# A change to a kernel

A Trainium2 kernel in raw Bass. Each change is traced through the code before it is run; then its result is given, and at the end why.

## The inputs

From the reference program:

~~~python
kernel_name = 'mk_macaron_d2_jaxref_r8_4b9b11'
~~~

The reference program's inputs, by name, type and shape:

~~~text
L0_attn_x: float32 [8, 512, 128]
L0_attn_ln1_g: float32 [128]
L0_attn_ln1_b: float32 [128]
L0_attn_ln2_g: float32 [128]
L0_attn_ln2_b: float32 [128]
L0_attn_Wq: float32 [128, 128]
L0_attn_bq: float32 [128]
L0_attn_Wk: float32 [128, 128]
L0_attn_bk: float32 [128]
L0_attn_Wv: float32 [128, 128]
L0_attn_bv: float32 [128]
L0_attn_Wi: float32 [128, 1]
L0_attn_bi: float32 [1]
L0_attn_Wf: float32 [128, 1]
L0_attn_bf: float32 [1]
L0_attn_Wo: float32 [128, 128]
L0_attn_bo: float32 [128]
L0_attn_W1: float32 [128, 384]
L0_attn_b1: float32 [384]
L0_attn_W2: float32 [384, 128]
L0_attn_b2: float32 [128]
L0_ffn_norm_w: float32 [128]
L0_ffn_w1: float32 [512, 128]
L0_ffn_w3: float32 [512, 128]
L0_ffn_w2: float32 [128, 512]
L0_ffn_gate_w: float32 [8, 128]
L0_ffn_a1: float32 [8, 16, 128]
L0_ffn_b1: float32 [8, 512, 16]
L0_ffn_a3: float32 [8, 16, 128]
L0_ffn_b3: float32 [8, 512, 16]
L0_ffn_a2: float32 [8, 16, 512]
L0_ffn_b2: float32 [8, 128, 16]
L1_attn_Wk: float32 [128, 128]
L1_attn_Wq: float32 [128, 128]
L1_attn_Wv: float32 [128, 128]
L1_attn_Wa: float32 [128, 128]
L1_attn_Wb: float32 [128, 128]
L1_ffn_centroids: float32 [8, 128]
L1_ffn_ln_g: float32 [8, 128]
L1_ffn_ln_b: float32 [8, 128]
L1_ffn_w1: float32 [8, 128, 512]
L1_ffn_b1: float32 [8, 512]
L1_ffn_w2: float32 [8, 512, 128]
L1_ffn_b2: float32 [8, 128]
~~~

## The kernel

This version passes the check below. Parts that the changes do not touch are left out, as marked.

~~~python
from contextlib import ExitStack
import numpy as np
import concourse.bass as bass
from concourse import mybir
F32 = mybir.dt.float32
F32R = mybir.dt.float32r
BF16 = mybir.dt.bfloat16
I32 = mybir.dt.int32
ALU = mybir.AluOpType
ACT = mybir.ActivationFunctionType
AX = mybir.AxisListType.X
P = 128
T = 4
S = P * T
NCH = 8
E = 8
R = 16
# ... lines 18 to 24 stand in the diff
NROWS = EXTRA + E * P
STAGES = [("l0f", 0), ("l0a", 0), ("l0f", 1), ("l1f", 0), ("l1a", 0), ("l1f", 1)]
class Sem:
    def __init__(self, sem, per_chunk=1):
        self.sem, self.k = sem, per_chunk
    def __call__(self, g, n=None, ago=0):
        v = g * self.k + ((self.k if n is None else n) - ago * self.k)
        return self.sem, (max(v, 0) if isinstance(v, int) else v)
class Item:
# ... lines 34 to 53 stand in the diff
            return ctx.enter_context(nc.sbuf_tensor(name, shape, dt))
        def sem(name, per_chunk=1):
            return Sem(ctx.enter_context(nc.semaphore(name)), per_chunk)
        def tok(ap):
            return ap.rearrange("p (t d) -> p t d", t=T)
        bank = [ctx.enter_context(nc.psum_tensor(f"bank{i}", [P, S], F32)) for i in range(8)]
        x = sb("x", [P, NCH * T, P])
# ... lines 61 to 67 left out
        vecs = sb("vecs", [P, 8]); bif = sb("bif", [P, 2]); wif = sb("wif", [P, 2])
        wi_b = sb("wi_b", [P, P]); wf_b = sb("wf_b", [P, P])
# ... lines 70 to 77 left out
        yn = [sb(f"yn{i}", [P, T, P]) for i in range(2)]
# ... lines 79 to 93 left out
        hT, gi, gf, go = tT, sil[0], sil[1], act_[0][0]
        iv, num, den, oaT = act_[0][1], act_[1][0], act_[1][1], gab[0][1]
        denc = sb("denc", [P, 2, T])
        z, h2, h2T = sb("z", [P, T, P]), sb("h2", [P, T, P]), gab[1][0]
        mpre, mlk, msq, moT = mT[0] + mT[1][:1], wT[0] + wT[1][:1], ua + ud[:1], oT
# ... lines 99 to 105 left out
        alpha = sb("alpha", [P, NCH * T])
        nxt = sb("nxt", [P, E])
        pos = sb("pos", [P, T, E]); slot = sb("slot", [P, T]); slot_i = [sb(f"slot_i{i}", [P, T], I32) for i in range(4)]
        slots = sb("slots", [P, NCH * T]); oh_all = sb("oh_all", [P, NCH * T, E]); shift = sb("shift", [P, E])
        moved = sb("moved", [P, NCH * T, E]); offs = sb("offs", [P, NCH * T]); out_rows = sb("out_rows", [P, NCH * T], I32)
# ... lines 111 to 139 left out
        loads = whole(
            ("wif", wif), ("wv", wv), ("wo", wo), ("wm1", wm1),
            ("bm1", bm1), ("wm2", wm2), ("wk_l1", wk_l1), ("wq_l1", wq_l1), ("wv_l1", wv_l1), ("waT", waT), ("wbT", wbT),
            ("cen", cen), ("lng", lng), ("lnb", lnb))
        loads += [(vecs[:, 0:7], d["vecs"]), (bif[:, :], d["bif"].to_broadcast([P, 2])),
                  (eb2b[:, :, :].rearrange("p e d -> p (e d)"), d["eb2"].to_broadcast([P, E * P]))]
        late_loads = whole(("e1", e1), ("e2", e2)) + [(eb1b[:, :, :].rearrange("p e f -> p (e f)"), d["eb1"].to_broadcast([P, E * J * P]))]
        late_loaded, ffn_loaded, weights_loaded, x0_loaded, x_loaded, x_stored = sem("late_loaded"), sem("ffn_loaded"), sem("weights_loaded"), sem("x0_loaded"), sem("x_loaded"), sem("x_stored")
        zeroed, constants = sem("zeroed"), sem("constants", 8 + 2 * E)
        prod_ready, prod_saved, scaled, spread, weight_high, weight_low = (
            sem("prod_ready"), sem("prod_saved"), sem("scaled"), sem("spread"), sem("weight_high"), sem("weight_low"))
        x_done, bn_done, stats_ready = sem("x_done"), sem("bn_done", 4), sem("stats_ready")
        scale_steps, normed, transposed = sem("scale_steps", 2), sem("normed"), sem("transposed")
# ... lines 153 to 162 left out
        hT_saved, gates_ready, gates_saved = sem("hT_saved"), sem("gates_ready", 4), sem("gates_saved", 3)
        scan_steps, oa_ready, oab_ready = sem("scan_steps", 3), sem("oa_ready"), sem("oab_ready")
        z_ready, bn2_done, stats2_ready, scale2_steps = sem("z_ready"), sem("bn2_done", 4), sem("stats2_ready"), sem("scale2_steps")
        normed2, h2T_ready, h2T_saved = sem("normed2"), sem("h2T_ready"), sem("h2T_saved")
        m_ready, m_saved, m_leaky, m_squared = sem("m_ready", 3), sem("m_saved", 3), sem("m_leaky", 3), sem("m_squared", 3)
        den_steps = sem("den_steps", 2)
        mo_ready, moT_saved, mback_ready, z_added = sem("mo_ready"), sem("moT_saved"), sem("mback_ready"), sem("z_added")
# ... lines 170 to 189 left out
        block = ctx.enter_context(nc.Block())
        STEPS = [(0, 0), (1, 0), (0, 1), (1, 1), (2, 0), (3, 0), (2, 1), (3, 1)]
        LAST = [STEPS.index((j, 1)) + 1 for j in range(J)]
# ... lines 193 to 203 stand in the diff
        def experts(eng, kept, n0, n3, *tiles):
            if n0 is None or isinstance(n0.c, int):
                return [expert_of(eng, t) if t is not None else None for t in tiles]
            at = (n0.p - 1) % 4
            if at == 0:
                kept[:] = window(eng, tab_e, n3.c, 7, E - 1)
            return [kept[at + {n3: 0, n0: 3}.get(t, 2)] for t in tiles]
        def before_stage(eng, stage):
            if stage in AFTER:
                eng.wait_ge(*ob_ready(NT * (STAGES[stage - 1][1] + 1), ago=1))
            else:
                eng.wait_ge(*x_done(NCH * stage, ago=1))
        def first_chunk(ch):
            return ch.stage == 0 and isinstance(ch.c, int) and ch.c == 0
        def xc(ch):
            return x[:, bass.ds(ch.c * T, T), :]
# ... lines 220 to 223 left out
        def _(sp):
# ... lines 225 to 229 left out
            for dst, src in loads:
                sp.dma_start(dst, src).then_inc(weights_loaded.sem, 16)
            sp.wait_ge(*constants(0))
            sp.dma_start(rows_in[EXTRA:, :].rearrange("(n p) d -> p n d", p=P), zeros8).then_inc(extra_zeroed.sem, 16)
            l0_stages = [n for n, (kind, _) in enumerate(STAGES) if kind == "l0f"]
            if l0_stages:
                sp.wait_ge(*x_done(NCH * l0_stages[-1] + NCH - 1))
            for dst, src in late_loads:
                sp.dma_start(dst, src).then_inc(late_loaded.sem, 16)
            for call in range(CALLS):
                sp.wait_ge(*ends_ready(call))
                for r in window(sp, pad_i, 0, E, EXTRA - P):
                    sp.dma_start(rows_in[bass.ds(r, P), :], zrow[:, :]).then_inc(padded.sem, 16)
                sp.wait_ge(*tabs_ready(call))
                sp.wait_ge(*padded(call))
                for i in range(4):
                    sp.wait_ge(*scattered[i](NCH // 4 * (call + 1), ago=1))
                if call == 0:
# ... lines 248 to 252 left out
                def store(t, b):
                    sp.wait_ge(*ob_ready(t + NT * call))
# ... lines 255 to 257 left out
                def step(t, b, r=None):
                    if not isinstance(t, int) or t + 4 < NT:
                        sp.wait_ge(*tile_T(t + NT * call))
                        load(t + 4, b, r)
                    if not isinstance(t, int) or t >= 3:
                        store(t - 3, (b + 1) % 4)
                for b in range(4):
                    step(b, b)
                with sp.Fori(0, NT // 4 - 2) as i:
                    starts = window(sp, tab_row, 4 * i + 8, 4, NROWS - P)
                    for b in range(4):
                        step(4 * i + (4 + b), b, starts[b])
                for t in range(NT - 4, NT + 3):
                    step(t, t % 4)
            o = out.rearrange("a s d -> (a s) d").rearrange("(n p) d -> p n d", p=P)
            with sp.Fori(0, NCH) as c:
                sp.wait_ge(*(arrived(c + NCH * (CALLS - 1)) if STAGES[-1][0] == "l1f" else x_done(c + NCH * (len(STAGES) - 1))))
                sp.dma_start(o[:, bass.ds(c * T, T), :], x[:, bass.ds(c * T, T), :]).then_inc(x_stored.sem, 16)
            sp.wait_ge(x_stored.sem, 16 * NCH)
        @block.tensor
        def _(pe):
            mm, tr = nc.tensor.matmul, nc.tensor.transpose
            def transpose4(dst, src):
                for t in range(T):
                    last = tr(bank[dst][:, t * P:(t + 1) * P], src(t), ident[:, :])
                return last
# ... lines 284 to 288 left out
            def products():
                pe.wait_ge(weights_loaded.sem, 16 * len(loads))
                mm(bank[0][:, 0:P], waT[:, :], wk_l1[:, :], start=True, stop=True).then_inc(prod_ready.sem, 1)
                mm(bank[1][:, 0:P], wv_l1[:, :], wbT[:, :], start=True, stop=True).then_inc(prod_ready.sem, 1)
# ... lines 293 to 299 stand in the diff
                        return
                    (j, s), g, p = STEPS[k - 1], main.g, main.p
                    f = slice(j * P, (j + 1) * P)
# ... lines 303 to 306 left out
                    for i, (h, base, lora, ready, read) in enumerate(((BH1, w1s, b1s, h1_ready, silu_done),
# ... lines 308 to 318 left out
                def down(j):
                    if main is None:
                        return
                    g = main.g
                    if j == 0:
                        pe.wait_ge(*r_ready(g, ago=1))
                        pe.wait_ge(*x_done(main.gs, ago=1))
                    pe.wait_ge(*act_done(g, LAST[j]))
                    for s in range(2):
                        mm(bank[BV[s]][:, :], a2[:, j, :], act_[s][j % 2][:, :], start=j == 0, stop=j == J - 1)
                    pe.wait_ge(*summed(g, j + 1))
                    mm(bank[BOUT][:, :], w2[:, j, :], gsum[j % 2][:, :], start=j == 0, stop=False
                       ).then_inc(hidden_used.sem, 1)
# ... lines 332 to 342 left out
                def up(i):
# ... lines 344 to 359 left out
                if pre is not None:
                    pe.wait_ge(*normed(pre.gs))
                    pe.wait_ge(*u_masked(pre.g, ago=1))
                    transpose4(BMISC, lambda t: yn[pre.p][:, t, :]).then_inc(transposed.sem, 1)
# ... lines 364 to 377 left out
                down(0)
# ... lines 379 to 385 left out
                down(1)
                if pre is not None:
                    pe.wait_ge(*slot_w(pre.g))
                mask(2, lambda t: wts[:, t:t + 1].to_broadcast([P, P]))
# ... lines 390 to 397 stand in the diff
                    g = nrm.g
                    pe.wait_ge(*oa_ready(g))
                    pe.wait_ge(*m_saved(g, ago=2))
                    transpose4(5, lambda t: oaT[:, t * P:(t + 1) * P])
                    for t in range(T):
                        last = mm(bank[6][:, t:t + 1], den[0:1, t * P:(t + 1) * P], ones[0:1, 0:1], start=True, stop=True)
                    last.then_inc(oab_ready.sem, 1)
                if gat is not None:
                    pe.wait_ge(*hT_saved(gat.g))
                    pe.wait_ge(*gates_saved(gat.g, ago=1))
                    pe.wait_ge(*scan_steps(gat.g, 1, ago=1))
                    for b, w in ((1, wi_b), (2, wf_b), (3, wo), (0, wv)):
                        mm(bank[b][:, :], w[:, :], hT[gat.p][:, :], start=True, stop=True).then_inc(gates_ready.sem, 1)
                if up is not None:
                    pe.wait_ge(*normed2(up.g))
                    transpose4(7, lambda t: h2[:, t, :]).then_inc(h2T_ready.sem, 1)
                if dn is not None:
                    pe.wait_ge(*m_squared(dn.g))
                    pe.wait_ge(*x_done(dn.gs, ago=1))
# ... lines 417 to 422 stand in the diff
                    pe.wait_ge(*m_saved(g, ago=1))
                    pe.wait_ge(*z_ready((nrm or up).g))
                    for j in range(JM):
                        if j == 2:
                            pe.wait_ge(*m_saved(g, 1))
                        mm(bank[5 + j % 2][:, :], wm1[:, j * P:(j + 1) * P], h2T[:, :], start=True, stop=True
                           ).then_inc(m_ready.sem, 1)
# ... lines 430 to 442 stand in the diff
                    pe.wait_ge(*xnT_saved(g))
                    pe.wait_ge(*aff_saved(g, ago=1))
# ... lines 445 to 448 left out
                if pre is not None:
                    pe.wait_ge(*normed(pre.gs))
# ... lines 451 to 487 left out
            def l1_attn(nx, st, pre, main):
                def rows(n):
# ... lines 490 to 509 left out
                rows(0)
                if pre is not None:
                    pe.wait_ge(*normed(pre.gs))
                    pe.wait_ge(*v_saved(pre.g, ago=1))
                    transpose4(7, lambda t: yn[pre.p][:, t, :]).then_inc(transposed.sem, 1)
                rows(1)
                rows(2)
                rows(3)
# ... lines 518 to 520 left out
                rows(4)
# ... lines 522 to 524 left out
                        last = mm(bank[7][:, t * P:(t + 1) * P], yT[pre.p][:, t * P:(t + 1) * P], wuT[:, :],
                                  start=True, stop=True)
                    last.then_inc(v_ready.sem, 1)
# ... lines 528 to 538 stand in the diff
        @block.scalar
        def _(act):
            af = nc.scalar.activation
            act.wait_ge(ffn_loaded.sem, 16 * len(ffn_loads))
            for dst, w, f in SPLITS:
                af(dst[0], w[:, :], ACT.Copy, scale=f).then_inc(weight_high.sem, 1)
# ... lines 545 to 552 stand in the diff
                act.wait_ge(prod_ready.sem, 3)
                af(gmat[:, :], bank[2][:, 0:P], ACT.Copy).then_inc(prod_saved.sem, 1)
            def l0_ffn(st, pre, main, tail):
                def silu(k):
# ... lines 557 to 561 left out
                    af(sil[(k - 1) % 2][:, :], bank[BH1[STEPS[k - 1][0] % 2]][:, :], ACT.Silu).then_inc(silu_done.sem, 1)
                def mask(n, dst, **affine):
# ... lines 564 to 569 left out
                    af(dst[:, :], bank[BMISC][:, :], ACT.Copy, **affine).then_inc(maskT_saved.sem, 1)
                silu(1)
                silu(2)
                if tail is not None:
                    act.wait_ge(*out_ready(tail.g))
                    act.wait_ge(*back_ready(tail.g, ago=1))
                    af(oT[:, :], bank[BOUT][:, :], ACT.Copy).then_inc(outT_saved.sem, 1)
                if pre is not None:
                    act.wait_ge(*transposed(pre.gs))
                    act.wait_ge(*hidden_used(pre.g, ago=2))
                    af(tT[pre.p][:, :], bank[BMISC][:, :], ACT.Copy, scale=normw[:, 0:1])
                    af(ts[pre.p][0], bank[BMISC][:, :], ACT.Copy, scale=normw[:, 0:1]).then_inc(t_ready.sem, 1)
                silu(3)
                silu(4)
                if pre is not None:
                    act.wait_ge(*delta(pre.g))
                    act.wait_ge(*maskT_ready(pre.g, ago=1))
                    af(th[:, :], dlt[:, :], ACT.Tanh, scale=0.5).then_inc(tanh_done.sem, 1)
                    act.wait_ge(*tanh_done(pre.g))
                    af(wts[:, :], th[:, :], ACT.Copy, scale=-0.5, bias=0.5).then_inc(slot_w.sem, 1)
# ... lines 590 to 594 left out
                mask(3, wT[pre.p][1] if pre is not None else None, scale=-1.0, bias=1.0)
                silu(7)
                silu(8)
                if pre is not None:
                    g, p = pre.g, pre.p
                    act.wait_ge(*h3_ready(g, ago=2))
                    for i in range(2):
                        for k, (dst, src) in enumerate(((uas[p][i][0], ua[i]), (uds[p][i][0], ud[i]))):
                            act.wait_ge(*u_masked(g, 2 * i + k + 1))
                            af(dst, src[:, :], ACT.Copy).then_inc(u_high.sem, 1)
            def l0_attn(st, pre, gat, nrm, up, dn):
                if gat is not None:
                    g = gat.g
                    act.wait_ge(*oa_ready(g, ago=1))
                    for n, (b, dst, bias) in enumerate(((1, gi, bif[:, 0:1]), (2, gf, bif[:, 1:2]), (3, go, vecs[:, 5:6]))):
                        act.wait_ge(*gates_ready(g, n + 1))
                        af(dst[:, :], bank[b][:, :], ACT.Sigmoid, bias=bias).then_inc(gates_saved.sem, 1)
                if up is not None:
                    act.wait_ge(*h2T_ready(up.g))
                    af(h2T[:, :], bank[7][:, :], ACT.Identity, bias=vecs[:, 3:4], scale=vecs[:, 2:3]).then_inc(h2T_saved.sem, 1)
                if dn is not None:
# ... lines 616 to 632 stand in the diff
                        act.wait_ge(*m_leaky(g, j + 1))
                        af(msq[j][:, :], mlk[j][:, :], ACT.Square).then_inc(m_squared.sem, 1)
            def route(st, pre, srt):
                if pre is not None:
                    act.wait_ge(*transposed(pre.gs))
                    act.wait_ge(*aff_ready(pre.g, ago=2))
                    af(xnT[pre.p % 2][:, :], bank[6][:, :], ACT.Copy).then_inc(xnT_saved.sem, 1)
                if srt is not None:
                    act.wait_ge(*alpha_arg(srt.g))
                    act.wait_ge(*alpha_ready(srt.g, ago=1))
                    af(alt[:, :], ala[:, :], ACT.Tanh, scale=0.5).then_inc(alpha_tanh.sem, 1)
            def expert(n0, n1, n2, n3):
                e_n0, = experts(act, kept_act, n0, n3, n0)
                if n0 is not None:
# ... lines 647 to 649 left out
                    af(xlT[p][:, :], bank[4 + p][:, 0:P], ACT.Identity, bias=lnb[:, bass.ds(e, 1)], scale=lng[:, bass.ds(e, 1)]
                       ).then_inc(xlT_saved.sem, 1)
                if n2 is not None:
# ... lines 653 to 655 left out
                    af(hbT[p][:, :], bank[2 + p][:, :], ACT.Relu).then_inc(hbT_saved.sem, 1)
            def l1_attn(nx, st, pre, main):
                def rows(n):
# ... lines 659 to 661 left out
                    if n < T:
# ... lines 663 to 666 left out
                        af(pr_[k][:, :], bank[k][:, :], ACT.Exp, bias=nmx[:, k:k + 1], accum_out=rs[:, k:k + 1]
                           ).then_inc(exp_done.sem, 1)
                    if 1 <= n <= T:
# ... lines 670 to 672 left out
                        af(pT[k][:, :], bank[2 + k][:, :], ACT.Copy).then_inc(pT_saved.sem, 1)
                rows(0)
                if pre is not None:
                    act.wait_ge(*transposed(pre.gs))
                    act.wait_ge(*ao_ready(pre.g, ago=2))
                    af(yT[pre.p][:, :], bank[7][:, :], ACT.Copy).then_inc(yT_saved.sem, 1)
                rows(1)
                rows(2)
                rows(3)
                if pre is not None:
                    act.wait_ge(*zT_ready(pre.g))
                    af(zT[pre.p][:, :], bank[7][:, :], ACT.Copy).then_inc(zT_saved.sem, 1)
                rows(4)
                if pre is not None:
# ... lines 687 to 698 stand in the diff
        def _(dve):
            v = nc.vector
            bc = lambda ap: ap.unsqueeze(2).to_broadcast([P, T, E])
            def aggregate(g, halves, tmp, meanvar, done, ready, squares):
                even, odd = (lambda n: halves[:, :, n]), (lambda n: halves[:, :, 3 + n])
                dve.wait_ge(*done(g, 1))
                v.tensor_tensor(tmp[:, 0, :], even(1), odd(1), ALU.add)
                v.tensor_tensor(tmp[:, 1, :], even(1), odd(1), ALU.subtract)
                v.tensor_tensor(tmp[:, 2, :], even(2), odd(2), ALU.add).then_inc(done.sem, 1)
                dve.wait_ge(*done(g, 2))
                v.tensor_scalar(meanvar[:, :, 0], tmp[:, 0, :], 0.5, None, ALU.mult)
                v.scalar_tensor_tensor(tmp[:, 3, :], tmp[:, 1, :], 0.25, tmp[:, 1, :], ALU.mult, ALU.mult).then_inc(done.sem, 1)
                dve.wait_ge(*done(g, 3))
                v.scalar_tensor_tensor(meanvar[:, :, 1], tmp[:, 2, :], 1.0 / P, tmp[:, 3, :], ALU.mult, ALU.add
                                       ).then_inc(done.sem, 1)
                dve.wait_ge(*done(g, 4))
                for dst, f, c in squares:
                    last = v.tensor_scalar(dst, meanvar[:, :, 1], f, c, ALU.mult, ALU.add)
                last.then_inc(ready.sem, 1)
            def statistics(st, eps2, rows=(1, 3)):
                if st is None:
                    return
                if st.stage:
                    dve.wait_ge(*x_done(st.gs, ago=NCH))
                elif isinstance(st.c, int) and st.c == 1:
                    dve.wait_ge(x_loaded.sem, 16)
                v.memset(held[:, 0:1], 0.0)
                for t in range(T):
                    last = v.bn_stats(stats[:, t, :], xc(st)[:, t, :])
                last.then_inc(bn_done.sem, 1)
                p = st.p % 2
                aggregate(st.gs, stats, part, mv[p], bn_done, stats_ready, [
                    (sc[p][:, r - 1, :], *((1.0, EPS_LN) if r == 1 else (1.0 + eps2, eps2 * EPS_LN))) for r in rows])
            def normalise(pre, row, residual, free=None):
                if pre is None:
                    return
                p, yp = pre.p % 2, (yn4 if free else yn)[pre.p]
                dve.wait_ge(*scale_steps(pre.gs))
                dve.wait_ge(*transposed(pre.gs, ago=2))
                if free:
                    dve.wait_ge(*free)
                    v.tensor_tensor(invs[:, :], sc[p][:, 2, :], sc[p][:, 3, :], ALU.mult).then_inc(inv_steps.sem, 1)
                for on, dst, r in ((residual, ys[p], 1), (True, yp, row)):
                    for t in range(T * on):
                        last = v.tensor_scalar(dst[:, t, :], xc(pre)[:, t, :], mv[p][:, t, 0:1], sc[p][:, r, t:t + 1],
                                               ALU.subtract, ALU.mult)
                last.then_inc(normed.sem, 1)
                if free:
                    dve.wait_ge(*inv_steps(pre.g, 1))
                    v.tensor_tensor(inv[p][:, :], invs[:, :], sc[p][:, 1, :], ALU.mult).then_inc(inv_steps.sem, 1)
            def l0_ffn(st, pre, main, tail):
                def hidden(k):
# ... lines 751 to 757 left out
                    v.tensor_tensor(a[:, :], bank[BH3[j % 2]][:, :], sil[(k - 1) % 2][:, :], ALU.mult).then_inc(act_done.sem, 1)
# ... lines 759 to 762 left out
                    v.tensor_tensor(gab[s][j % 2][:, :], a[:, :], wT[p][s][:, :], ALU.mult).then_inc(weighted.sem, 1)
                def top2(s):
# ... lines 765 to 775 left out
                    else:
                        dve.wait_ge(*onehots(g, 1))
                        link(v.scalar_tensor_tensor(lg2[:, :, :], oh[0][:, :, :, 0], -3e38, lg[:, :, :], ALU.mult, ALU.add), 5)
                    link(v.tensor_reduce(mx[:, 2 * s, :], l[:, :, :], AX, ALU.max), n + 1)
                    link(v.tensor_tensor(gt[:, :, :], l[:, :, :], bc(mx[:, 2 * s, :]), ALU.is_ge), n + 2)
                    link(v.tensor_tensor(pr[:, :, :], gt[:, :, :], pri[:, :, :], ALU.mult), n + 3)
                    link(v.tensor_reduce(mx[:, 2 * s + 1, :], pr[:, :, :], AX, ALU.max), n + 4)
                    for t in range(T):
                        last = v.tensor_tensor(oh[s][:, t, :, :], pr[:, t, :].unsqueeze(2).to_broadcast([P, E, R]),
                                               mx[:, 2 * s + 1, t:t + 1].unsqueeze(2).to_broadcast([P, E, R]), ALU.is_equal)
# ... lines 786 to 789 left out
                def masked(i):
# ... lines 791 to 796 left out
                    v.tensor_tensor(ua[i][:, :], bank[BMISC][:, :], mT[p][0][:, :], ALU.mult).then_inc(u_masked.sem, 1)
                    v.tensor_tensor(ud[i][:, :], bank[BMISC][:, :], mdT[:, :], ALU.mult).then_inc(u_masked.sem, 1)
                hidden(1)
                normalise(pre, 3, False)
                hidden(2)
                if tail is not None:
                    dve.wait_ge(*back_ready(tail.g))
                    v.scalar_tensor_tensor(xc(tail), tok(bank[BOUT][:, :]), 0.5, xc(tail), ALU.mult, ALU.add
# ... lines 805 to 810 left out
                if pre is not None and first_chunk(pre):
                    for n, (dst, w, f) in enumerate(SPLITS):
                        dve.wait_ge(weight_high.sem, n + 1)
# ... lines 814 to 824 stand in the diff
                    dve.wait_ge(*masks_weighted(g))
                    dve.wait_ge(*out_ready(g, ago=1))
                    v.tensor_tensor(r1[:, :], bank[BV[0]][:, :], mT[p][0][:, :], ALU.mult)
                    v.tensor_tensor(r2[:, :], bank[BV[1]][:, :], mT[p][1][:, :], ALU.mult).then_inc(r_steps.sem, 2)
                    dve.wait_ge(*r_steps(g))
                    v.tensor_tensor(rr[:, :], r1[:, :], r2[:, :], ALU.add).then_inc(r_ready.sem, 1)
            def l0_attn(st, pre, gat, nrm, up, dn):
                if up is not None:
                    dve.wait_ge(*scale2_steps(up.g))
                    dve.wait_ge(*h2T_ready(up.g, ago=1))
                    for t in range(T):
                        last = v.tensor_scalar(h2[:, t, :], z[:, t, :], mv2[:, t, 0:1], sc2[:, 1, t:t + 1],
# ... lines 837 to 842 stand in the diff
                    dve.wait_ge(*den_steps(g, 1))
                    v.reciprocal(denc[:, 1, :], denc[:, 0, :]).then_inc(den_steps.sem, 1)
                    dve.wait_ge(*den_steps(g, 2))
                    for t in range(T):
                        last = v.scalar_tensor_tensor(z[:, t, :], bank[5][:, t * P:(t + 1) * P], denc[:, 1, t:t + 1],
                                                      ys[nrm.p][:, t, :], ALU.mult, ALU.add)
                    last.then_inc(z_ready.sem, 1)
                    dve.wait_ge(*z_ready(g))
                    v.memset(held[:, 0:1], 0.0)
# ... lines 852 to 878 stand in the diff
                    dve.wait_ge(*z_added(dn.g))
                    v.tensor_tensor(xc(dn), tok(bank[4][:, :]), xc(dn), ALU.add).then_inc(x_done.sem, 1)
                statistics(st, EPS_LN)
            def route(st, pre, srt):
                normalise(pre, 3, True, scattered[pre.p](pre.h, ago=1) if pre is not None else None)
                if srt is not None:
# ... lines 885 to 895 left out
                    v.tensor_tensor(ala[:, :], mx[:, 0, :], inv[p][:, :], ALU.mult).then_inc(alpha_arg.sem, 1)
                    link(v.tensor_tensor(gt[:, :, :], lg[:, :, :], bc(mx[:, 0, :]), ALU.is_ge), 2)
                    link(v.tensor_tensor(pr[:, :, :], gt[:, :, :], pri[:, :, :], ALU.mult), 3)
                    link(v.tensor_reduce(mx[:, 1, :], pr[:, :, :], AX, ALU.max), 4)
                    v.tensor_tensor(oh1[p][:, :, :], pr[:, :, :], bc(mx[:, 1, :]), ALU.is_equal).then_inc(top1_done.sem, 1)
                statistics(st, EPS_LN)
                if pre is not None:
                    dve.wait_ge(*normed(pre.gs))
                    v.scalar_tensor_tensor(xc(pre), ys[pre.p % 2][:, :, :], 0.5, xc(pre), ALU.mult, ALU.add).then_inc(x_done.sem, 1)
                if srt is not None:
                    dve.wait_ge(*rank_ready(g))
                    dve.wait_ge(*top1_done(g))
                    v.tensor_tensor(pos[:, :, :], bank[5][:, 0:T * E].rearrange("p (t e) -> p t e", t=T),
                                    nxt[:, :].unsqueeze(1).to_broadcast([P, T, E]), ALU.add).then_inc(row_steps.sem, 1)
                    dve.wait_ge(*row_steps(g, 1))
                    v.tensor_tensor(nxt[:, :], bank[5][:, T * E:T * E + E], nxt[:, :], ALU.add).then_inc(rank_read.sem, 1)
                    v.tensor_tensor(pos[:, :, :], pos[:, :, :], oh1[p][:, :, :], ALU.mult).then_inc(row_steps.sem, 1)
                    dve.wait_ge(*row_steps(g, 2))
                    v.tensor_reduce(slot[:, :], pos[:, :, :], AX, ALU.add).then_inc(row_steps.sem, 1)
# ... lines 915 to 920 left out
                    v.tensor_scalar(alpha[:, bass.ds(srt.c * T, T)], alt[:, :], 0.25, 0.25, ALU.mult, ALU.add
                                    ).then_inc(alpha_ready.sem, 1)
            def tables(call):
                def link(ins, n):
                    ins.then_inc(tab_steps.sem, 1)
                    dve.wait_ge(*tab_steps(call, n))
                dve.wait_ge(*alpha_ready(NCH * call + NCH - 1))
                v.tensor_copy(pad_i[:, :], nxt[:, :]).then_inc(ends_ready.sem, 1)
                link(v.tensor_tensor(cnt[:, :], nxt[:, :], region[:, :], ALU.subtract), 1)
                link(v.tensor_scalar(cnt_i[:, :], cnt[:, :], float(P - 1), None, ALU.add), 2)
                link(v.tensor_scalar(nt_i[:, :], cnt_i[:, :], P.bit_length() - 1, None, ALU.arith_shift_right), 3)
                link(v.tensor_copy(ntf[:, :], nt_i[:, :]), 4)
                v.tensor_scalar(jump[:, :], ntf[:, :], float(-P), float(REGION), ALU.mult, ALU.add)
                link(v.tensor_tensor_scan(ends[:, :], one8[:, :], ntf[:, :], 0.0, ALU.mult, ALU.add), 5)
                over_e = lambda ap, n=NT: ap.unsqueeze(1).to_broadcast([P, n, E])
                link(v.tensor_tensor(past[:, :, :], tile_no[:, :].unsqueeze(2).to_broadcast([P, NT, E]), over_e(ends[:, :]),
                                     ALU.is_ge), 6)
                v.tensor_reduce(tab[:, 0, :], past[:, :, :], AX, ALU.add)
                link(v.tensor_tensor(hop[:, :, :], past[:, :, :], over_e(jump[:, :]), ALU.mult), 7)
                link(v.tensor_reduce(tab[:, 1, :], hop[:, :, :], AX, ALU.add), 8)
                link(v.tensor_tensor(shift[:, :], ends[:, :], ntf[:, :], ALU.subtract), 9)
                link(v.scalar_tensor_tensor(shift[:, :], shift[:, :], float(P), region[:, :], ALU.mult, ALU.subtract), 10)
# ... lines 943 to 948 left out
            def expert(n0, n1, n2, n3):
                e_n1, e_n3 = experts(dve, kept_dve, n0, n3, n1, n3)
                if n1 is not None:
# ... lines 952 to 954 left out
                    v.tensor_tensor(hb[p][:, :], bank[p][:, :], eb1b[:, bass.ds(e, 1), :].rearrange("p a f -> p (a f)"), ALU.add
                                    ).then_inc(hb_ready.sem, 1)
                if n3 is not None:
# ... lines 958 to 960 left out
                    v.tensor_tensor(ob[n3.p][:, :], bank[6 + p][:, 0:P], eb2b[:, bass.ds(e, 1), :].rearrange("p a d -> p (a d)"), ALU.add
# ... lines 962 to 967 left out
            def arrive(ch):
# ... lines 969 to 971 left out
                for t in range(T):
                    xt = xc(ch)[:, t, :]
                    last = v.scalar_tensor_tensor(xt, got[ch.p][:, t, :], alpha[:, bass.ds(ch.c * T + t, 1)], xt,
                                                  ALU.mult, ALU.add)
                last.then_inc(arrived.sem, 1)
                dve.wait_ge(*arrived(ch.g))
            def l1_attn(nx, st, pre, main):
                def rows(n):
# ... lines 980 to 982 left out
                    if n < T:
# ... lines 984 to 988 left out
                        v.tensor_scalar(nmx[:, k], mxr[:, k], -1.0, None, ALU.mult).then_inc(nmax_done.sem, 1)
# ... lines 990 to 993 left out
                    if n >= 2:
                        dve.wait_ge(*rsum_done(g, n - 1))
                        dve.wait_ge(*ao_ready(g, n - 1))
                        xi = xc(main)[:, n - 2, :]
                        v.scalar_tensor_tensor(xi, bank[4 + n % 2][:, 0:P], rsi[:, n - 2:n - 1], xi, ALU.mult, ALU.add
                                               ).then_inc(ao_done.sem, 1)
                rows(0)
                normalise(pre, 1, False)
                fetch(nx)
                rows(1)
                rows(2)
                rows(3)
                arrive(st)
                rows(4)
                statistics(st, None, rows=(1,))
                rows(5)
# ... lines 1010 to 1013 left out
            dve.wait_ge(x0_loaded.sem, 16)
            for stage, (kind, call) in enumerate(STAGES):
# ... lines 1016 to 1023 stand in the diff
                    dve.wait_ge(late_loaded.sem, 16 * len(late_loads))
                    pipeline(dve, NT, 4, 4, call, stage, expert, first=5)
            if STAGES[-1][0] == "l1f":
# ... lines 1027 to 1029 left out
                pipeline(dve, NCH, 2, 2, CALLS - 1, stage, last_chunks)
        @block.gpsimd
        def _(pool):
# ... lines 1033 to 1054 left out
            def scales(st, rows=(1, 3)):
                if st is None:
                    return
                pool.wait_ge(*stats_ready(st.gs))
                pool.wait_ge(*normed(st.gs, ago=2))
                for r in rows:
                    pool.tensor_tensor(sc[st.p % 2][:, r, :], sc[st.p % 2][:, r - 1, :], neghalf[:, :], ALU.pow
                                       ).then_inc(scale_steps.sem, 2 // len(rows))
            def l0_ffn(st, pre, main, tail):
                def total(j):
# ... lines 1065 to 1069 left out
                    pool.tensor_tensor(out=gsum[j % 2][:, :], in0=gab[0][j % 2][:, :], in1=gab[1][j % 2][:, :], op=ALU.add
# ... lines 1071 to 1079 left out
                if pre is not None:
                    pool.wait_ge(*maskT_saved(pre.g, 2))
                    pool.wait_ge(*u_masked(pre.g, ago=1))
# ... lines 1083 to 1089 stand in the diff
                    for i in range(2):
                        for k, (dst, src) in enumerate(((uas[p][i], ua[i]), (uds[p][i], ud[i]))):
# ... lines 1092 to 1097 stand in the diff
                    for s in range(2):
                        m = mT[pre.p][s]
                        pool.tensor_tensor(out=m[:, :], in0=m[:, :], in1=wT[pre.p][s][:, :], op=ALU.mult
                                           ).then_inc(masks_weighted.sem, 1)
# ... lines 1102 to 1110 stand in the diff
                pool.wait_ge(*ready(g))
                pool.tensor_tensor(out=held[:, n:n + 1], in0=one8[:, 0:1], in1=one8[:, 0:1], op=ALU.mult).then_inc(done.sem, 1)
            def route(st, pre, srt):
                scales(st)
# ... lines 1115 to 1124 left out
                    pool.indirect_dma_start(got[nx.p][:, t, :], None, rows_out[:, :],
                                            bass.IndirectOffsetOnAxis(gslot[nx.p][:, t:t + 1], 0)).then_inc(gathered[nx.p].sem, 16)
            def l1_attn(nx, st, pre, main):
# ... lines 1128 to 1135 stand in the diff
            if STAGES[-1][0] == "l1f":
                pipeline(pool, NCH, 2, 2, CALLS - 1, stage, lambda nx, ch: gather(nx))
def kernel(**inputs):
    import concourse.bacc as bacc
    from concourse.bass_utils import run_bass_kernel_spmd as run
# ... lines 1141 to 1143 left out
    lay = {
# ... lines 1145 to 1153 left out
        "vecs": np.stack([i[a + n] for n in ("ln1_g", "ln1_b", "ln2_g", "ln2_b", "bv", "bo", "b2")], axis=1),
        "bif": np.stack([i[a + "bi"], i[a + "bf"]], axis=1),
        "wif": np.concatenate([i[a + "Wi"], i[a + "Wf"]], axis=1),
# ... lines 1157 to 1165 left out
    d = {n: nc.dram_tensor(n + "_dram", w.shape, mybir.dt.from_np(w.dtype), kind="ExternalInput").ap() for n, w in lay.items()}
    out = nc.dram_tensor("out", i["L0_attn_x"].shape, F32, kind="ExternalOutput").ap()
    build(nc, d, out)
    r = run(nc, [{n + "_dram": w for n, w in lay.items()}], core_ids=[0])
    return r.results[0]["out"]
~~~

## The check

Each version is built for the chip and then run in the instruction-level simulator with its race detector on. The run must end, and the outputs must be finite and agree with the reference within bounds. A version can fail by a data race, a semaphore race, a deadlock, NaN or inf, wrong values, a read of memory that it has not written, or a refusal by the build. The simulator fills memory that was never written with NaN and refuses most reads of bytes that still belong to an earlier tile. The race detector takes semaphore waits and drains, with what follows from them, as order. Queue order serves between TensorE's matmuls and transposes, except in the row-tile case below; on another engine it does not order a compute instruction's write after an earlier compute instruction's read, whatever the distance. It also counts as data races, when nothing orders them, two engines on one PSUM bank and 32-partition quadrant, reads included; two matmuls from different row tiles of one tiling mode into one bank and quadrant; and two Pool instructions in which different Q7 cores both read or both write the same 16 partitions, the cores being counted from each operand's start partition. A wait on an engine's compute instruction covers its earlier compute instructions. Most reads of SBUF or PSUM bytes last written under another tensor's name are refused, padding included.

## Change 1, to the kernel above

~~~diff
--- before.py
+++ after.py
@@ -18,7 +18,7 @@
 J = 4
 JM = 3
 EPS_LN, EPS_RMS, EPS_DEN = 1e-5, 1e-6, 1e-6
-LORA = 2.0
+LORA, LEAK = 2.0, 0.01
 REGION = NCH * S + P
 NT = NCH * S // P + E
 EXTRA = E * REGION
@@ -34,20 +34,26 @@
     def __init__(self, c, p, q, count, unit, call, stage):
         self.c, self.p, self.g, self.h = c, p, c + count * call, q + count // unit * call
         self.gs, self.stage = c + count * stage, stage
-def pipeline(eng, count, unit, lanes, call, stage, body, first=0):
-    def item(s, i=None):
+def step(s, count, unit, lanes, call, stage, body, i=None):
+    def item(s):
         if i is None:
             return Item(s, s % unit, s // unit, count, unit, call, stage) if 0 <= s < count else None
         return Item(unit * i + s, s % unit, i + s // unit, count, unit, call, stage)
+    body(*[item(s - n) for n in range(lanes)])
+def pipeline(eng, count, unit, lanes, call, stage, body, first=0, skip=0, early=()):
+    args = (count, unit, lanes, call, stage, body)
     first = max(lanes, unit, first)
     rounds = (count - first) // unit
-    for s in range(first):
-        body(*[item(s - n) for n in range(lanes)])
+    for s in range(skip, first):
+        step(s, *args)
     with eng.Fori(0, rounds) as i:
         for s in range(first, first + unit):
-            body(*[item(s - n, i) for n in range(lanes)])
+            step(s, *args, i)
     for s in range(first + unit * rounds, count + lanes - 1):
-        body(*[item(s - n) for n in range(lanes)])
+        for at, run in early:
+            if at == s:
+                run()
+        step(s, *args)
 def build(nc, d, out):
     with ExitStack() as ctx:
         def sb(name, shape, dt=F32):
@@ -193,11 +199,24 @@
         BH1, BH3, BV, BOUT, BMISC = (0, 1), (2, 3), (4, 5), 6, 7
         zeros8 = zrow[:, :].unsqueeze(1).to_broadcast([P, E, P])
         SPLITS = [(a1s, a1, 1.0), (a3s, a3, 1.0), (w1s, w1, 1.0), (b1s, b1, LORA), (w3s, w3, 1.0), (b3s, b3, LORA)]
-        OTHER = next((n for n, (kind, _) in enumerate(STAGES) if kind != "l0f"), None)
         CALLS = sum(kind == "l1f" for kind, _ in STAGES)
         AFTER = {n + 1 for n, (kind, _) in enumerate(STAGES) if kind == "l1f"}
         def expert_of(eng, tile):
             return eng.value_load(tab_e[0:1, bass.ds(tile.c, 1)], min_val=0, max_val=E - 1)
+        LANES = {"l0f": 4, "l0a": 6, "l1f": 3, "l1a": 4}
+        UNIT = {"l0f": 2, "l0a": 2, "l1f": 4, "l1a": 2}
+        def steps_early(stage):
+            if stage in (-1, len(STAGES) - 1) or STAGES[stage][0] == "l1f" or STAGES[stage + 1][0] == "l1a":
+                return 0
+            return 2 if STAGES[stage][0] == "l0f" and STAGES[stage + 1][0] == "l0a" else 1
+        def run_stage(eng, stage, bodies):
+            def args(n):
+                kind, call = STAGES[n]
+                return NCH, UNIT[kind], LANES[kind], call, n, bodies[kind]
+            n = steps_early(stage)
+            end = NCH + LANES[STAGES[stage][0]] - 1
+            early = [(end - n + k, lambda k=k: step(k, *args(stage + 1))) for k in range(n)]
+            pipeline(eng, *args(stage), skip=steps_early(stage - 1), early=early)
         def window(eng, row, first, n, most):
             return nc.values_load_multi_w_load_instructions(row[0:1, bass.ds(first, n)], engines=(eng.engine,),
                                                             min_val=0, max_val=most)[1]
@@ -293,7 +312,6 @@
                 pe.wait_ge(prod_saved.sem, 1)
                 mm(bank[2][:, 0:P], wq_l1[:, :], wak[:, :], start=True, stop=True).then_inc(prod_ready.sem, 1)
                 pe.wait_ge(prod_saved.sem, 3)
-                pe.wait_ge(spread.sem, 2)
             def l0_ffn(st, pre, main, tail):
                 def hidden(k):
                     if main is None:
@@ -390,8 +408,8 @@
                 hidden(7)
                 up(0)
                 hidden(8)
+                down(2)
                 up(1)
-                down(2)
                 down(3)
             def l0_attn(st, pre, gat, nrm, up, dn):
                 if nrm is not None:
@@ -417,6 +435,13 @@
                     for j in range(JM):
                         last = mm(bank[4][:, :], wm2[:, j, :], msq[j][:, :], start=j == 0, stop=j == JM - 1)
                     last.then_inc(mo_ready.sem, 1)
+                if pre is not None:
+                    pe.wait_ge(*normed(pre.gs))
+                    if up is not None:
+                        pe.wait_ge(*h2T_saved(up.g))
+                    else:
+                        pe.wait_ge(*hT_saved(pre.g, ago=1))
+                    transpose4(7, lambda t: yn[pre.p][:, t, :]).then_inc(transposed.sem, 1)
                 if up is not None:
                     g = up.g
                     pe.wait_ge(*h2T_saved(g))
@@ -430,13 +455,6 @@
                 if dn is not None:
                     pe.wait_ge(*moT_saved(dn.g))
                     transpose4(4, lambda t: moT[:, t * P:(t + 1) * P]).then_inc(mback_ready.sem, 1)
-                if pre is not None:
-                    pe.wait_ge(*normed(pre.gs))
-                    if up is not None:
-                        pe.wait_ge(*h2T_saved(up.g))
-                    else:
-                        pe.wait_ge(*hT_saved(pre.g, ago=1))
-                    transpose4(7, lambda t: yn[pre.p][:, t, :]).then_inc(transposed.sem, 1)
             def route(st, pre, srt):
                 if srt is not None:
                     g, p = srt.g, srt.p % 2
@@ -528,11 +546,12 @@
                 rows(5)
             for stage, (kind, call) in enumerate(STAGES):
                 before_stage(pe, stage)
-                if stage == OTHER:
-                    products()
-                lanes, body = {"l0f": (4, l0_ffn), "l0a": (6, l0_attn), "l1f": (3, route), "l1a": (4, l1_attn)}[kind]
-                pipeline(pe, NCH, 4 if kind == "l1f" else 2, lanes, call, stage, body)
+                if kind == "l0a":
+                    pe.wait_ge(spread.sem, 2)
+                run_stage(pe, stage, {"l0f": l0_ffn, "l0a": l0_attn, "l1f": route, "l1a": l1_attn})
                 if kind == "l1f":
+                    if call == 0:
+                        products()
                     pe.wait_ge(*tabs_ready(call))
                     pe.wait_ge(late_loaded.sem, 16 * len(late_loads))
                     pipeline(pe, NT, 4, 4, call, stage, expert, first=5)
@@ -545,8 +564,6 @@
             af(b2[:, :], b2[:, :], ACT.Copy, scale=LORA).then_inc(scaled.sem, 1)
             def products():
                 act.wait_ge(weights_loaded.sem, 16 * len(loads))
-                for n, w in enumerate((wi_b, wf_b)):
-                    af(w[:, :], wif[:, n:n + 1].to_broadcast([P, P]), ACT.Copy).then_inc(spread.sem, 1)
                 act.wait_ge(prod_ready.sem, 2)
                 af(wak[:, :], bank[0][:, 0:P], ACT.Copy).then_inc(prod_saved.sem, 1)
                 af(wuT[:, :], bank[1][:, 0:P], ACT.Copy).then_inc(prod_saved.sem, 1)
@@ -616,17 +633,17 @@
                     act.wait_ge(*mo_ready(dn.g))
                     act.wait_ge(*mback_ready(dn.g, ago=1))
                     af(moT[:, :], bank[4][:, :], ACT.Identity, bias=vecs[:, 6:7]).then_inc(moT_saved.sem, 1)
+                if pre is not None:
+                    act.wait_ge(*transposed(pre.gs))
+                    act.wait_ge(*gates_ready(pre.g, ago=2))
+                    af(hT[pre.p][:, :], bank[7][:, :], ACT.Identity, bias=vecs[:, 1:2], scale=vecs[:, 0:1]
+                       ).then_inc(hT_saved.sem, 1)
                 if up is not None:
                     g = up.g
                     act.wait_ge(*m_leaky(g, ago=1))
                     for j in range(JM):
                         act.wait_ge(*m_ready(g, j + 1))
                         af(mpre[j][:, :], bank[5 + j % 2][:, :], ACT.Identity, bias=bm1[:, j:j + 1]).then_inc(m_saved.sem, 1)
-                if pre is not None:
-                    act.wait_ge(*transposed(pre.gs))
-                    act.wait_ge(*gates_ready(pre.g, ago=2))
-                    af(hT[pre.p][:, :], bank[7][:, :], ACT.Identity, bias=vecs[:, 1:2], scale=vecs[:, 0:1]
-                       ).then_inc(hT_saved.sem, 1)
                 if up is not None:
                     act.wait_ge(*mo_ready(g, ago=1))
                     for j in range(JM):
@@ -687,12 +704,15 @@
                     act.wait_ge(*v_ready(pre.g))
                     af(fl(vu[pre.p]), bank[7][:, :], ACT.Copy).then_inc(v_saved.sem, 1)
             for stage, (kind, call) in enumerate(STAGES):
+                if kind == "l0a":
+                    act.wait_ge(weights_loaded.sem, 16 * len(loads))
+                    for n, w in enumerate((wi_b, wf_b)):
+                        af(w[:, :], wif[:, n:n + 1].to_broadcast([P, P]), ACT.Copy).then_inc(spread.sem, 1)
                 before_stage(act, stage)
-                if stage == OTHER:
-                    products()
-                lanes, body = {"l0f": (4, l0_ffn), "l0a": (6, l0_attn), "l1f": (3, route), "l1a": (4, l1_attn)}[kind]
-                pipeline(act, NCH, 4 if kind == "l1f" else 2, lanes, call, stage, body)
+                run_stage(act, stage, {"l0f": l0_ffn, "l0a": l0_attn, "l1f": route, "l1a": l1_attn})
                 if kind == "l1f":
+                    if call == 0:
+                        products()
                     act.wait_ge(*tabs_ready(call))
                     pipeline(act, NT, 4, 4, call, stage, expert, first=5)
         @block.vector
@@ -814,11 +834,11 @@
                         v.scalar_tensor_tensor(dst[1], w[:, :], f, dst[0].bitcast(F32), ALU.mult, ALU.subtract
                                                ).then_inc(weight_low.sem, 1)
                 hidden(6)
-                statistics(st, EPS_RMS, rows=(3,))
                 hidden(7)
                 masked(0)
                 hidden(8)
                 masked(1)
+                statistics(st, EPS_RMS, rows=(3,))
                 if main is not None:
                     g, p = main.g, main.p
                     dve.wait_ge(*hidden_used(g))
@@ -837,6 +857,7 @@
                                                ALU.subtract, ALU.mult)
                     last.then_inc(normed2.sem, 1)
                 if nrm is not None:
+                    dve.wait_ge(*z_added(nrm.g, ago=1))
                     g = nrm.g
                     dve.wait_ge(*oab_ready(g))
                     v.tensor_scalar(denc[:, 0, :], bank[6][:, 0:T], EPS_DEN, None, ALU.add).then_inc(den_steps.sem, 1)
@@ -852,27 +873,26 @@
                     for t in range(T):
                         last = v.bn_stats(stats2[:, t, :], z[:, t, :])
                     last.then_inc(bn2_done.sem, 1)
+                normalise(pre, 3, True)
+                if nrm is not None:
                     aggregate(g, stats2, part2, mv2, bn2_done, stats2_ready, [(sc2[:, 0, :], 1.0, EPS_LN)])
-                    v.tensor_tensor(xc(nrm), xc(nrm), z[:, :, :], ALU.add).then_inc(z_added.sem, 1)
-                normalise(pre, 3, True)
                 if gat is not None:
                     g = gat.g
                     dve.wait_ge(*gates_saved(g))
                     dve.wait_ge(*gates_ready(g))
                     dve.wait_ge(*oab_ready(g, ago=1))
+                    dve.wait_ge(*oa_ready(g, ago=1))
                     v.scalar_tensor_tensor(iv[:, :], bank[0][:, :], vecs[:, 4:5], gi[:, :], ALU.add, ALU.mult
                                            ).then_inc(scan_steps.sem, 1)
                     v.tensor_tensor_scan(den[:, :], gf[:, :], gi[:, :], 0.0, ALU.mult, ALU.add).then_inc(scan_steps.sem, 1)
                     dve.wait_ge(*scan_steps(g, 1))
                     v.tensor_tensor_scan(num[:, :], gf[:, :], iv[:, :], 0.0, ALU.mult, ALU.add).then_inc(scan_steps.sem, 1)
-                    dve.wait_ge(*scan_steps(g, 3))
-                    v.tensor_tensor(oaT[:, :], num[:, :], go[:, :], ALU.mult).then_inc(oa_ready.sem, 1)
                 if up is not None:
                     g = up.g
                     for j in range(JM):
                         dve.wait_ge(*m_saved(g, j + 1))
                         dve.wait_ge(*m_squared(g, ago=1))
-                        v.scalar_tensor_tensor(mlk[j][:, :], mpre[j][:, :], 0.01, mpre[j][:, :], ALU.mult, ALU.max
+                        v.scalar_tensor_tensor(mlk[j][:, :], mpre[j][:, :], LEAK, mpre[j][:, :], ALU.mult, ALU.max
                                                ).then_inc(m_leaky.sem, 1)
                 if dn is not None:
                     dve.wait_ge(*mback_ready(dn.g))
@@ -1016,8 +1036,7 @@
                 if kind == "l1f":
                     v.tensor_copy(nxt[:, :], region[:, :]).then_inc(routing_reset.sem, 1)
                     dve.wait_ge(*routing_reset(call))
-                lanes, body = {"l0f": (4, l0_ffn), "l0a": (6, l0_attn), "l1f": (3, route), "l1a": (4, l1_attn)}[kind]
-                pipeline(dve, NCH, 4 if kind == "l1f" else 2, lanes, call, stage, body)
+                run_stage(dve, stage, {"l0f": l0_ffn, "l0a": l0_attn, "l1f": route, "l1a": l1_attn})
                 if kind == "l1f":
                     tables(call)
                     dve.wait_ge(*tabs_ready(call))
@@ -1083,7 +1102,6 @@
                     pool.tensor_tensor(out=mdT[:, :], in0=mT[pre.p][1][:, :], in1=mT[pre.p][0][:, :], op=ALU.subtract
                                        ).then_inc(mdiff_ready.sem, 1)
                 total(2)
-                scales(st, rows=(3,))
                 total(3)
                 if pre is not None:
                     g, p = pre.g, pre.p
@@ -1092,6 +1110,7 @@
                             pool.wait_ge(*u_high(g, 2 * i + k + 1))
                             pool.tensor_tensor(out=dst[1], in0=src[:, :], in1=dst[0].bitcast(F32), op=ALU.subtract
                                                ).then_inc(u_low.sem, 1)
+                scales(st, rows=(3,))
                 if pre is not None:
                     pool.wait_ge(*u_masked(pre.g))
                     pool.wait_ge(*maskT_saved(pre.g))
@@ -1102,9 +1121,17 @@
             def l0_attn(st, pre, gat, nrm, up, dn):
                 if nrm is not None:
                     g = nrm.g
+                    pool.wait_ge(*z_ready(g))
+                    pool.tensor_tensor(out=xc(nrm), in0=xc(nrm), in1=z[:, :, :], op=ALU.add).then_inc(z_added.sem, 1)
                     pool.wait_ge(*stats2_ready(g))
                     pool.wait_ge(*normed2(g, ago=1))
                     pool.tensor_tensor(sc2[:, 1, :], sc2[:, 0, :], neghalf[:, :], ALU.pow).then_inc(scale2_steps.sem, 1)
+                if gat is not None:
+                    g = gat.g
+                    pool.wait_ge(*scan_steps(g))
+                    pool.wait_ge(*gates_saved(g))
+                    pool.wait_ge(*oab_ready(g, ago=1))
+                    pool.tensor_tensor(out=oaT[:, :], in0=num[:, :], in1=go[:, :], op=ALU.mult).then_inc(oa_ready.sem, 1)
                 scales(st)
             def carry_wait(ready, g, done, n):
                 pool.wait_ge(*done(g, ago=1))
@@ -1128,8 +1155,7 @@
                 gather(nx)
                 scales(st, rows=(1,))
             for stage, (kind, call) in enumerate(STAGES):
-                lanes, body = {"l0f": (4, l0_ffn), "l0a": (6, l0_attn), "l1f": (3, route), "l1a": (4, l1_attn)}[kind]
-                pipeline(pool, NCH, 4 if kind == "l1f" else 2, lanes, call, stage, body)
+                run_stage(pool, stage, {"l0f": l0_ffn, "l0a": l0_attn, "l1f": route, "l1a": l1_attn})
                 if kind == "l1f":
                     for b in range(4):
                         pool.wait_ge(*tile_out[b](NT // 4 * (call + 1), ago=1))
~~~

### Trace

1. Hunks in the diff's order.
- Constant `LEAK = 0.01`.
- `pipeline` is split into `step` plus `skip` and `early`.
- `OTHER` goes; `LANES`, `UNIT`, `steps_early` and `run_stage` arrive.
- PE `products` loses its `spread` wait.
- PE l0_ffn: `down(2)` goes before `up(1)` (banks 4-7).
- PE l0_attn: the bank 7 transpose of `yn` moves ahead of the m matmuls.
- PE stage loop: `spread` is waited at l0a, and `products` runs after the first l1f route.
- ACT: the `wi_b`/`wf_b` spread leaves `products`; the `hT` copy moves earlier; the stage loop changes to match.
- DVE: `statistics` moves later in l0_ffn; a `z_added` wait is added; `normalise` goes before `aggregate`; the x+z add and the `oaT` product leave; an `oa_ready` wait is added.
- Pool: `scales` moves later; Pool takes over x+z and `oaT`.

2. `step` and `pipeline` by hand. `step(s, *args, i)` binds i last, so items are built as before. `early` runs only in the tail loop. Stage 0: lanes 4, first 4, rounds 2, tail 8..10. `steps_early(0)` is 2 and end is 11, so the entries stand at 9 and 10. Stage 1: lanes 6, first 6, rounds 1, tail 8..12, one entry at 12. Stages 2 and 4: one entry at 10. Stages 3 and 5: none. The `skip` values are 0, 2, 1, 1, 0, 1, so no step is lost or run twice. SP's own `def step` is local to that function. The count is consistent.

3. Does an early step read x too soon? Stage 1 step 0 runs `statistics` on chunk 0 with `x_done(st.gs, ago=NCH)`: gs 8 gives a wait for value 1, met at stage 0 step 3. Step 1 takes chunk 1, value 2. Stage 2's step 0 waits for 9, met at stage 1 step 5. All are met before the early point, so neither deadlock nor stale x arises.

4. Is bank 7 free for early step 1 of stage 1? PE waits `normed(8)`. DVE issues that `normalise` after stage 0's step 9, so the wait covers the bank 7 reads in `masked(0)` and `masked(1)`. The remaining stage 0 step 10 has only `tail`, on bank 6. `hT` is `tT`: chunk 0 writes `tT[0]`, last needed by `pre` chunk 6 at step 7, and ACT's `transposed` wait covers PE's earlier reads. Both are ordered.

5. What does ACT read in that early step? With s = 1, pre is chunk 0 and gat is None, so the body reaches `af(hT[pre.p][:, :], bank[7][:, :], ACT.Identity, bias=vecs[:, 1:2], scale=vecs[:, 0:1]`. `vecs` is written by SP's DMA from `loads`: `(vecs[:, 0:7], d["vecs"])`, signalled on `weights_loaded`. ACT's new order is `run_stage(act, 0, ...)`, which contains this early step, and only at the next trip `if kind == "l0a": act.wait_ge(weights_loaded.sem, 16 * len(loads))`. The read therefore precedes ACT's only printed wait before stage 1.

6. Could another engine carry the order to ACT? The early `af` waits `transposed(8)` and `gates_ready(pre.g, ago=2)`. The latter is 0*4 + 4 - 8, clipped to 0.
`transposed(8)` comes from PE, behind `normed(8)`, which follows `scale_steps(8)` from Pool and `stats_ready(8)` from DVE. PE's `weights_loaded` wait is now in `products()` after stage 3's route, and its `spread` wait follows `run_stage(pe, 0)`. Formerly `OTHER` was 1, and both engines waited in `products()` before any attention step.
ACT's opening wait is `ffn_loaded`, a different semaphore. DVE's printed load waits before that step are `x0_loaded` and `x_loaded`. The Trainium skill says two DMAs through the same engine are not ordered, so x loads or FFN loads landing does not show that `vecs` has landed. SP's later `x_done` wait gates `late_loads`, and no completion of `loads` passes through it. Lines 225-229, 1010-1013 and 1033-1054 are left out; no printed line of them or around them waits on `weights_loaded`. Nothing printed orders the DMA write of `vecs` before this read.

7. Are the other weights covered? The `wif` read follows ACT's wait. PE reads `wv`, `wo` and `wm1` after `spread`, which carries it. DVE's `vecs[:, 4:5]` follows `gates_ready`, from PE after `spread`. `wi_b` is first read at step 2. Only the early `hT` copy is exposed.

8. Pool's x+z. It waits `z_ready(g)`; DVE's `xc(dn)` add waits `z_added(dn.g)`; DVE rewrites z after `z_added(nrm.g, ago=1)`. DVE's own earlier reads of z for `h2` are covered by `den_steps(g, 1)`. Closed.

9. Pool's `oaT`. It reads `num` after `scan_steps(g)` (3 per chunk) and `go` after `gates_saved(g)`, and it overwrites `oaT` after `oab_ready(g, ago=1)`. DVE's rewrite of `iv` and `num` waits `oa_ready(g, ago=1)`, which also covers the earlier scan. ACT's rewrite of `go` has the same wait. All operands are SBUF, so legal for Pool.

10. Does the attention order form a cycle? In a middle trip DVE does up, nrm z, `normalise(pre)`, aggregate, gat. `normalise` needs Pool's `scales` from the previous trip. Pool does nrm, gat, scales; its gat needs DVE's scans, which need PE's gates, issued before PE waits `normed(pre)`. PE's m matmuls follow the transpose, and ACT drains bank 7 for `pre` before the m copies. `h2T_saved(up.g)` frees bank 7, and at the next trip `hT_saved(gat.g)` frees it again. No cycle.

11. l0_ffn order. `down(2)` waits `act_done` of step 7 and `summed(g, 3)`. Both depend on work up to hidden 7, already issued; `up(1)` is not needed. DVE's `statistics` precedes its `masks_weighted` wait, while Pool's `scales` precedes that signal. This completes.

12. Late `products`. PE writes banks 0-2 after stage 2's x_done chain. ACT's `gmat` copy precedes its expert copies, so `xlT_saved` covers it before bank 2 is reused. The declarations of `wak` and `wuT` are in left-out lines; no fault is shown.

13. Weighing. The schedule, the Pool transfers and the reorderings all close. The open item is step 5: ACT's bias and scale read of `vecs` in stage 1's early step 1, unordered against the DMA that fills it. The data would probably have landed by then, so the values may well be right, but the race detector counts order rather than time. The forecast is a data race on `vecs`, with a left-out wait on `weights_loaded` as the only escape.

Verdict before the run: it fails with a data race (chance of passing: 14 in 100).

### Result

The version failed with a data race.

~~~text
RaceCondition: Single-core race (core 0)
READ(vecs) without proper synchronization with prior op WRITE(vecs) that updates weights_loaded to 240, but this READ only waited on weights_loaded >= 0. The prior op is SDMA packets on HWDGE queue of SP (qSPDynamicHW) engines 0,1,2,3,4,5,6,7,8,9,10,11,12,13,14,15 (#26 on engine 0).
Prior Instruction I-79 :  SP DMACopy out=[dt.float32@vecs_set:[[8, 128], [1, 7]]] in=[dt.float32@vecs_dram_set:[[7, 128], [1, 7]]] queue=qSPDynamicHW mode=Copy oob_is_err=True cce_op=AluOpType.bypass single_packet=False ant_dge_precooked=True  update:S[weights_loaded]+=16
Current Instruction I-6377 : ACT Activation wait:S[gates_ready]>=0 out=[dt.float32@tT0_set:[[512, 128], [1, 512]]] in=[dt.float32@bank7_set:[[512, 128], [1, 512]], dt.float32@vecs_set+1:[[8, 128], [1, 1]], dt.float32@vecs_set:[[8, 128], [1, 1]], 0] func=ActivationFunctionType.Identity  update:S[hT_saved]++1
~~~

## Trying a fix

Steps 5 and 6 found this: I-6377 is ACT's early `hT` copy, with `vecs` columns 1 and 0 as bias and scale, and I-79 is SP's fill, fifteenth of `loads` (240 = 15 * 16). ACT needs the `weights_loaded` wait before chunk 0's copy.

~~~diff
--- before.py
+++ after.py
@@ -637,4 +637,6 @@
                     act.wait_ge(*transposed(pre.gs))
                     act.wait_ge(*gates_ready(pre.g, ago=2))
+                    if isinstance(pre.c, int) and pre.c == 0:
+                        act.wait_ge(weights_loaded.sem, 16 * len(loads))
                     af(hT[pre.p][:, :], bank[7][:, :], ACT.Identity, bias=vecs[:, 1:2], scale=vecs[:, 0:1]
                        ).then_inc(hT_saved.sem, 1)
~~~

Chunk 0's attention item is built with an integer `c`, so ACT waits once, for all 17 loads (272), before its first `vecs` read, and later reads follow on ACT. SP issues `loads` before its `constants` and `x_done` waits, so no printed cycle arises. The early steps stay. The remaining risk is a second race hidden by this one, in the moved products, Pool transfers or aliases in left-out lines. Chance of passing: 82 in 100.

The patched version passed the check.

The pass confirms the forecast: one full `weights_loaded` wait ahead of chunk 0's copy orders the read, and no second fault showed in this check; the patched version was not run on a chip. It cures the fault and keeps the early steps, the Pool transfers and the reorderings. ACT's early step can now stall on all 17 loads, not only `vecs`. ACT's later wait at the `l0a` boundary stays, now redundant. The printed lines show no other read of `loads` data left unordered.

## Why change 1 failed

The deciding rule is in the message, and the Trainium skill's DMA page agrees: only the full completion increment shows that data has landed. Before the change, ACT's `products()` ran at stage 1 and took that wait ahead of all attention steps, so queue order on ACT put each `vecs` read after it. A chip has the same unordered read, so stale scale and bias are possible, though unlikely to show so late in stage 0 (not run).

The trace in hindsight. The forecast was right. Step 5 decided it and step 6 closed the indirect routes; both hold. Recounted: early entries at 9 and 10, waits for 1 and 9, `gates_ready` at 0 + 4 - 8, clipped to 0. The result settles step 6's doubt that an unprinted line might wait on `weights_loaded` for ACT. Step 12 leaves the declarations of `wak` and `wuT` unseen. The patched version keeps the schedule, the Pool transfers and the reorderings, so the check raised nothing against steps 8 to 12.

To carry over. When a pipeline change runs a stage's first steps inside the previous stage, check every one-time wait that stands at the stage boundary: each engine's first early read of a DMA-loaded tensor, scale and bias operands included, must still be ordered after the load, as here by the full load wait, on its own queue or through a signal from an engine that has passed it.
